# A change to a kernel

A Trainium2 kernel in Tile. Each change is traced through the code before it is run; then its result is given, and at the end why.

## The inputs

The reference program's inputs, by name, type and shape:

~~~text
x: float32 [128, 128, 256]
adj: float32 [128, 128, 128]
L0_gnn_w_se: float32 [3, 256]
L0_gnn_b_se: float32 [3]
L0_gnn_conv1_w: float32 [256, 256, 1]
L0_gnn_bn1_g: float32 [256]
L0_gnn_bn1_b: float32 [256]
L0_gnn_bn1_m: float32 [256]
L0_gnn_bn1_v: float32 [256]
L0_gnn_conv2_w: float32 [256, 256, 17]
L0_gnn_bn2_g: float32 [256]
L0_gnn_bn2_b: float32 [256]
L0_gnn_bn2_m: float32 [256]
L0_gnn_bn2_v: float32 [256]
L0_gnn_w_msg: float32 [256, 256]
L0_gnn_b_msg: float32 [256]
L0_gnn_w_ih: float32 [768, 512]
L0_gnn_b_ih: float32 [768]
L0_gnn_w_hh: float32 [768, 256]
L0_gnn_b_hh: float32 [768]
L1_gnn_W1: float32 [5, 256, 512]
L1_gnn_b1: float32 [5, 512]
L1_gnn_W2: float32 [5, 512, 256]
L1_gnn_b2: float32 [5, 256]
L1_gnn_fusion_w: float32 [5]
~~~

## The kernel

This version passes the check below. Parts that the changes do not touch are left out, as marked.

~~~python
from contextlib import ExitStack
import numpy as np
import concourse.bass as bass
import concourse.tile as tile
from concourse import mybir
from concourse._compat import with_exitstack
FP = mybir.dt.float32
AF = mybir.ActivationFunctionType
ALU = mybir.AluOpType
PSUM = bass.MemoryType.PSUM
DRAM = bass.MemoryType.DRAM
B, N, D = 128, 128, 256
TAPS, PAD = 17, 8
HID = 512
EPS = 1e-5
P = 128
GB = 4
NQ = B // GB
F = 48
OB = F - TAPS + 1
NB = N // OB
BG = P // NB
BQ = BG // GB
NBAT = B // BG
NF = F // 2 - 1
HB = NB // 2 * F
SB = 16
QS = SB // GB
NBLK = B // SB
GROUPS = [list(range(25)), list(range(9)), [0, 9, 10, 11, 12, 13, 14],
          [6, 7, 8, 12, 13, 14], [3, 4, 5, 9, 10, 11]]
NG = len(GROUPS)
SIZES = [len(g) for g in GROUPS]
OFFS = [sum(SIZES[:i]) for i in range(NG)]
NR = sum(SIZES)
NN = 25
RP = 64
WIDE = 32
def _runs():
    out = []
    for g, nodes in enumerate(GROUPS):
        i = 0
        while i < len(nodes):
            j = i
            while j + 1 < len(nodes) and nodes[j + 1] == nodes[j] + 1:
                j += 1
            out.append((OFFS[g] + i, nodes[i], j - i + 1))
            i = j + 1
    return out
# ... lines 50 to 118 left out
    at, o = {}, 0
    for name, a in parts.items():
        at[name] = (o, o + a.shape[1])
        o += a.shape[1]
    return np.concatenate(list(parts.values()), 1).astype(np.float32), at
CONSTS, CAT = _constants()
CFIRST = CAT["tap"][1]
VECS = [("bn1_g", 2), ("bn1_b", 2), ("bn1_m", 2), ("bn1_v", 2), ("bn2_g", 2), ("bn2_b", 2),
# ... lines 127 to 131 left out
NVEC = _o
class Lane:
    def __init__(self, programs, ahead=1, weight=1.0):
        self.waiting, self.ahead, self.weight = list(programs), ahead, weight
        self.running = []
        self.done = 0.0
    def fill(self, now):
        while self.waiting and len(self.running) < self.ahead:
            self.running.append([self.waiting.pop(0), now])
        return bool(self.running)
    def first(self):
        return min(self.running, key=lambda r: r[1])
class Order:
    def __init__(self):
        self.now = 0.0
    def run(self, *lanes, until=None):
        for lane in lanes:
            lane.done = 0.0
        while True:
            live = [lane for lane in lanes if lane.fill(self.now)]
            if not live or (until is not None and until not in live):
                return
            live.sort(key=lambda lane: lane.done / lane.weight)
            picks = [(lane, lane.first()) for lane in live]
            lane, r = next((p for p in picks if p[1][1] <= self.now),
                           min(picks, key=lambda p: p[1][1]))
            self.now = max(self.now, r[1])
            step = next(r[0], None)
            if step is None:
                lane.running.remove(r)
                continue
            self.now += step[0]
            lane.done += step[0]
            r[1] = self.now + step[1]
@with_exitstack
def kernel_body(ctx: ExitStack, tc: tile.TileContext, x, adj, consts, vecs, w_se, conv1_w,
# ... lines 168 to 170 left out
    dr = ctx.enter_context(tc.tile_pool(name="dr", bufs=1, space=DRAM))
    cp = ctx.enter_context(tc.tile_pool(name="cp", bufs=1))
    wp = ctx.enter_context(tc.tile_pool(name="wp", bufs=1))
    f2 = ctx.enter_context(tc.tile_pool(name="f2", bufs=2))
    pgat = ctx.enter_context(tc.tile_pool(name="pgat", bufs=3, space=PSUM))
    ptmp = ctx.enter_context(tc.tile_pool(name="ptmp", bufs=5, space=PSUM))
    hTd = [dr.tile([P, 2, 512], FP, name=f"hTd{q}") for q in range(NQ)]
    wfd = dr.tile([F, D, D], FP, name="wfd")
    xmd = [dr.tile([P, 2, 512], FP, name=f"xmd{q}") for q in range(BQ)]
    yd = [dr.tile([P, F, D], FP, name=f"yd{b}") for b in range(NBAT)]
    x1d = [dr.tile([SB, WIDE, D], FP, name=f"x1d{b}") for b in range(NBLK)]
    cst = cp.tile([P, CONSTS.shape[1]], FP, name="cst")
    nc.scalar.dma_start(out=cst[:, :CFIRST], in_=consts[:, :CFIRST])
    vec = cp.tile([P, NVEC], FP, name="vec")
    nc.scalar.dma_start(out=vec, in_=vecs)
    def c(name):
        a, b = CAT[name]
        return cst[:, a:b]
    def v(name, i=None):
        a, b = VAT[name]
        return vec[:, a:b] if i is None else vec[:, a + i:a + i + 1]
    ident = c("ident")
    fwd, inv = c("fwd"), c("inv")
    def weight(pool, src, shape, pattern, name, eng, **kw):
        t = pool.tile(shape, FP, name=name)
        eng.dma_start(out=t, in_=src.rearrange(pattern, p=P, **kw))
        return t
    c1w = wp.tile([P, 2, D], FP, name="c1w")
    wse = wp.tile([P, 2, 67], FP, name="wse")
    wmsg = wp.tile([P, 2, D], FP, name="wmsg")
    bmsg = cp.tile([P, D], FP, name="bmsg")
    def load_late():
        nc.sync.dma_start(out=wse, in_=w_se.rearrange("(k p) o -> p k o", p=P))
        nc.sync.dma_start(out=cst[:, CFIRST:], in_=consts[:, CFIRST:])
        nc.sync.dma_start(out=wmsg, in_=w_msg.rearrange("(k p) o -> p k o", p=P))
        nc.sync.dma_start(out=bmsg, in_=b_msg.partition_broadcast(P))
    scl, sft = {}, {}
    brz = cp.tile([P, 4], FP, name="brz")
    brow = cp.tile([P, D], FP, name="brow")
    wse9 = wp.tile([P, 2, WIDE], FP, name="wse9")
    embb = cp.tile([P, 4], FP, name="embb")
    emb = c("emb")
    def moments(src, tag):
        st = f2.tile([P, 4, 6], FP, tag=tag + "st", name="st")
        mv = f2.tile([P, 4, 2], FP, tag=tag + "mv", name="mv")
        rs = f2.tile([P, 4], FP, tag=tag + "rs", name="rs")
        for t in range(4):
            nc.vector.bn_stats(st[:, t], src[:, t])
            nc.vector.bn_aggr(mv[:, t], st[:, t])
        nc.vector.tensor_scalar(rs, mv[:, :, 1], EPS, None, op0=ALU.add)
        nc.gpsimd.tensor_tensor(rs, rs, c("mhalf")[:, :4], ALU.pow)
        return mv, rs
    def normalize(dst, src, mv, rs):
        for t in range(4):
            nc.vector.tensor_scalar(dst[:, t], src[:, t], mv[:, t, 0:1], rs[:, t:t + 1],
                                    op0=ALU.subtract, op1=ALU.mult)
    def fold():
        s = cp.tile([P, 4], FP, name="s_bn")
        t = cp.tile([P, 4], FP, name="t_bn")
# ... lines 230 to 238 left out
        prow = ptmp.tile([P, 4, P], FP, tag="tmp", name="prow")
        wide = tw.tile([P, 4, P], FP, tag="wide", name="wide", bufs=1)
# ... lines 241 to 252 left out
        for slot, (i, k) in ((0, (0, 0)), (1, (0, 1)), (3, (1, 1)), (4, (1, 0))):
# ... lines 254 to 267 left out
    def fold_embedding():
        nc.vector.memset(wse9, 0.0)
        for role in range(3):
            nc.vector.tensor_copy(wse9[:, :, 3 * role:3 * role + 3], wse[:, :, :3])
        pbs = ptmp.tile([P, 512], FP, tag="tmp", name="pbs")
        nc.tensor.matmul(pbs[:, :1], c("sel"), v("b_se"), start=True, stop=True)
        bse = cp.tile([P, 1], FP, name="bse")
        nc.vector.tensor_copy(bse, pbs[:, :1])
        nc.vector.scalar_tensor_tensor(embb, emb[:, 4:8], bse, emb[:, 8:12],
                                       op0=ALU.mult, op1=ALU.add)
        yield 1.5, 0.0
    lab = ExitStack()
    ab = lab.enter_context(tc.tile_pool(name="ab", bufs=2, side="right"))
    xf = lab.enter_context(tc.tile_pool(name="xf", bufs=1, side="right"))
    LATE = {}
    X = xf.tile([P, 2, F, P], FP, name="X")
    XA, MOM, LOADED = {}, {}, set()
    A_DONE, B_DONE, G_DONE, C_DONE = set(), set(), {-1}, set()
    def load_x(t, q):
        for j in range(GB):
            nc.sync.dma_start(out=t[j * WIDE:(j + 1) * WIDE],
                              in_=x[q * GB + j].rearrange("(t n) c -> n t c", n=WIDE))
    def load_xa(q):
        LOADED.add(q)
        XA[q] = ab.tile([P, 4, D], FP, tag="xa", name=f"xa{q}")
        load_x(XA[q], q)
    def stage_a(q):
        while q // BQ and q // BQ - 1 not in B_DONE:
            yield 0.0, 1.0
        for n in range(q, min(q + 2, NQ)):
            if n not in LOADED:
                load_xa(n)
        if q not in MOM:
            MOM[q] = moments(XA[q], "a")
            normalize(XA[q], XA[q], *MOM[q])
            yield 0.0, 6.0
        xn = XA.pop(q)
        nxt = q + 1 if (q + 1) % BQ else None
        hT = ab.tile([P, 2, 512], FP, tag="hTa", name=f"hTa{q}", bufs=1)
        for cc in range(2):
            ph = ptmp.tile([P, 4, GB, WIDE], FP, tag="tmp", name=f"ph{q}_{cc}")
            for t in range(4):
                nc.tensor.transpose(ph[:, t].rearrange("p j n -> p (j n)"),
                                    xn[:, t, cc * P:(cc + 1) * P], ident)
            nc.scalar.activation(
                hT[:, cc].rearrange("p (j t n) -> p t j n", j=GB, t=4), ph, AF.Relu)
        yield 0.9, 1.5
        if q + 2 < NQ:
            load_xa(q + 2)
        nc.gpsimd.dma_start(out=hTd[q], in_=hT)
        h1 = ab.tile([P, GB, D], FP, tag="h1", name=f"h1{q}", bufs=1)
        for h in range(2):
            pc = ptmp.tile([P, 2, D], FP, tag="tmp", name=f"pc{q}_{h}")
            for i in range(2):
                for k in range(2):
                    nc.tensor.matmul(pc[:, i], hT[:, k, (2 * h + i) * N:(2 * h + i + 1) * N],
                                     c1w[:, k], start=(k == 0), stop=(k == 1))
            s = slice(2 * h, 2 * h + 2)
            nc.vector.tensor_tensor(h1[:, s], pc, brow[:, None, :].to_broadcast([P, 2, D]),
                                    ALU.add)
            nc.scalar.activation(h1[:, s], h1[:, s], AF.Relu)
            if h and nxt:
                MOM[nxt] = moments(XA[nxt], "a")
            yield 1.75, 1.6 * h
        for h in range(2):
            for k in range(2):
                pf = ptmp.tile([P, 2, D], FP, tag="tmp", name=f"pf{q}_{k}_{h}")
                for i in range(2):
                    nc.tensor.matmul(pf[:, i, :F * NB], h1[:, 2 * h + i, k * P:(k + 1) * P],
                                     fwd, start=True, stop=True)
                g0 = (q % BQ * GB + 2 * h) * NB
                dst = X[:, k, :, g0:g0 + 2 * NB].rearrange("p f (g b) -> p f g b", b=NB)
                src = pf[:, :, :F * NB].rearrange("p g (f b) -> p f g b", b=NB)
                if (k, h) == (0, 0):
                    nc.vector.tensor_copy(dst, src)
                else:
                    nc.scalar.activation(dst, src, AF.Copy)
            if h and nxt:
                normalize(XA[nxt], XA[nxt], *MOM[nxt])
            yield 1.3, 1.5 * h
        A_DONE.add(q)
    mid = ExitStack()
    tw = mid.enter_context(tc.tile_pool(name="tw", bufs=2))
    wts = []
    def load_taps(n, *engines):
        wt = tw.tile([P, 16, D], FP, tag="wt", name=f"wt{n}", bufs=4)
        src = conv2_w.rearrange("(r n i) t o -> n t r i o", r=4, n=4)[n]
        for r in range(4):
            engines[r % len(engines)].dma_start(out=wt[32 * r:32 * r + 16], in_=src[:16, r])
        engines[0].dma_start(out=wt[16::32], in_=src[16])
        wts.append(wt)
    def tap_weights():
        yield 0.0, 0.0
        for n in range(4):
# ... lines 362 to 364 left out
            for m in range(8):
                if m % 4 == 0:
                    ws = tw.tile([P, 2, 8, D], FP, tag="ws", name=f"ws{n}_{m}")
                pws = [ptmp.tile([P, 2, D], FP, tag="tmp", name=f"pw{n}_{m}_{h}")
# ... lines 369 to 383 left out
        wg = ctx.enter_context(tc.tile_pool(name="wg", bufs=1, reuse_waits="tile"))
        LATE["wrz"] = wg.tile([P, 7, 3, D], FP, name="wrz")
        LATE["wn"] = wg.tile([P, 7, 2, P], FP, name="wn")
        LATE["whn"] = wg.tile([P, 2, D], FP, name="whn")
        LATE["io"] = ctx.enter_context(tc.tile_pool(name="io", bufs=2, reuse_waits="tile"))
        LATE["fr"] = ctx.enter_context(tc.tile_pool(name="fr", bufs=1, reuse_waits="tile"))
        LATE["xf"] = lab.enter_context(
            tc.tile_pool(name="xw", bufs=3, side="right", reuse_waits="tile"))
    def stage_b(bat):
        while not all(q in A_DONE for q in range(bat * BQ, (bat + 1) * BQ)):
            yield 0.0, 0.5
        while "xf" not in LATE:
            yield 0.0, 0.5
        if bat == 0:
            yield 0.0, 12.0
        WF, xf = {}, LATE["xf"]
        def load_w(f):
            w = WF[f] = xf.tile([P, 2, 3, D], FP, tag="wf", name=f"wf{bat}_{f}")
            for k in range(2):
                nc.sync.dma_start(out=w[:, k, :2], in_=wfd[f::NF + 1, k * P:(k + 1) * P]
                                  .rearrange("s p o -> p s o"))
        XS = {}
        def add(f):
            XS[f] = xf.tile([P, 2, P], FP, tag="xs", name=f"xs{bat}_{f}", bufs=2)
            nc.gpsimd.tensor_tensor(XS[f], X[:, :, 2 * f], X[:, :, 2 * f + 1], ALU.add)
            nc.gpsimd.tensor_tensor(WF[f][:, :, 2], WF[f][:, :, 0], WF[f][:, :, 1], ALU.add)
        def product(ps, xk, f, s):
            for k in range(2):
                nc.tensor.matmul(ps, xk(k), WF[f][:, k, s], start=(k == 0), stop=(k == 1))
        for f in range(2):
            load_w(f)
        yield 0.0, 4.0
        late = None
        for f in range(NF + 1):
            if f + 2 <= NF:
                load_w(f + 2)
            if f < NF:
                add(f + 1)
            y = xf.tile([P, 2, D], FP, tag="y", name=f"y{bat}_{f}")
            pa = ptmp.tile([P, 2, D], FP, tag="tmp", name=f"pa{bat}_{f}")
            for s in range(2):
                product(pa[:, s], lambda k: X[:, k, 2 * f + s], f, s)
            if f == 0:
                nc.vector.tensor_copy(y, pa)
            else:
                pac = xf.tile([P, 2, D], FP, tag="pac", name=f"pac{bat}_{f}", bufs=2)
                nc.scalar.activation(pac, pa, AF.Copy)
                pb = ptmp.tile([P, D], FP, tag="tmp", name=f"pb{bat}_{f}")
                xs = XS.pop(f)
                product(pb, lambda k: xs[:, k], f, 2)
                nc.vector.tensor_sub(y[:, 0], pac[:, 0], pac[:, 1])
                nc.vector.tensor_add(pac[:, 0], pac[:, 0], pac[:, 1])
                nc.vector.tensor_sub(y[:, 1], pb, pac[:, 0])
            WF.pop(f)
            if late is not None:
                nc.gpsimd.dma_start(out=yd[bat][:, 2 * f - 2:2 * f], in_=late)
            late = y
            yield 1.7 if f == 0 else 2.6, 1.0
        nc.gpsimd.dma_start(out=yd[bat][:, F - 2:F], in_=late)
        B_DONE.add(bat)
    IN, IN2, X1, N_DONE = {}, {}, {}, set()
    def load_n(q):
        hT = LATE["io"].tile([P, 2, 512], FP, tag="hT", name=f"hT{q}")
        nc.sync.dma_start(out=hT, in_=hTd[q])
        ad = LATE["io"].tile([P, GB, N], FP, tag="adj", name=f"adj{q}")
        nc.sync.dma_start(out=ad, in_=adj[q * GB:(q + 1) * GB].rearrange("b n m -> n b m"))
        return hT, ad
    TH = {}
    def sums(name, q, x):
        t = LATE["fr"].tile([P, 4, D], FP, tag=name, name=f"{name}{q}")
        nc.vector.tensor_sub(t[:, 0], x[:, 0, D:], x[:, 0, :D])
        nc.vector.tensor_sub(t[:, 1], x[:, 1, D:], t[:, 0])
        nc.vector.tensor_sub(t[:, 2], x[:, 1, D:], x[:, 0, D:])
        nc.vector.tensor_sub(t[:, 3], t[:, 1], x[:, 1, :D])
        return t
    def load_yt(q, h):
        if q < NQ and q // BQ in B_DONE:
            IN2[q, h] = LATE["io"].tile([HB, GB, D], FP, tag="yt", name=f"yt{q}_{h}")
            x0 = (q % BQ * 2 + h) * GB
            nc.sync.dma_start(
                out=IN2[q, h],
                in_=yd[q // BQ].rearrange("(x b) f c -> (b f) x c", b=NB // 2)[:, x0:x0 + GB])
    def neighbours(q, hT, ad, xm):
        pse = ptmp.tile([P, 512], FP, tag="tmp", name=f"pse{q}")
# ... lines 468 to 471 left out
        ef = LATE["fr"].tile([P, 4, N], FP, tag="ef", name=f"ef{q}")
        for i in range(4):
            if i % 2 == 0:
                nc.vector.tensor_scalar(ef[:, i], pse[:, :N], emb[:, i:i + 1], embb[:, i:i + 1],
                                        op0=ALU.mult, op1=ALU.add)
            else:
                nc.scalar.activation(ef[:, i], pse[:, :N], AF.Identity, scale=emb[:, i:i + 1],
                                     bias=embb[:, i:i + 1])
        lr = LATE["fr"].tile([P, 2, N], FP, tag="lr", name=f"lr{q}")
# ... lines 481 to 483 left out
        for h in range(2):
            pm = ptmp.tile([P, 2, D], FP, tag="tmp", name=f"pm{q}_{h}")
            for i in range(2):
                j = 2 * h + i
                for k in range(2):
                    nc.tensor.matmul(pm[:, i], hT[:, k, j * N:(j + 1) * N], wmsg[:, k],
                                     start=(k == 0), stop=(k == 1))
            msg = LATE["fr"].tile([P, 2, D], FP, tag=f"msg{h}", name=f"msg{q}_{h}")
            nc.vector.tensor_tensor(msg, pm, bmsg[:, None, :].to_broadcast([P, 2, D]), ALU.add)
            nc.scalar.activation(msg, msg, AF.Relu)
            msgs.append(msg)
            yield 1.75, 0.0
        pds = [ptmp.tile([P, 2, N], FP, tag="tmp", name=f"pd{q}_{j}") for j in range(GB)]
        aT = LATE["fr"].tile([P, GB, N], FP, tag="aT", name=f"aT{q}")
        for j in range(GB):
            rows = slice(j * WIDE, (j + 1) * WIDE)
            nc.tensor.matmul(pds[j][:, 0], lr[rows, 0], lr[rows, 1], start=True, stop=True)
        for j in range(GB):
            nc.tensor.transpose(pds[j][:, 1], ad[:, j], ident)
        for j in range(GB):
            nc.scalar.activation(aT[:, j], pds[j][:, 0], AF.Exp)
            nc.vector.tensor_mul(aT[:, j], aT[:, j], pds[j][:, 1])
        yield 0.9, 3.0
        for h in range(2):
            px = ptmp.tile([P, 2, 2, N], FP, tag="tmp", name=f"px{q}_{h}")
            for i in range(2):
                for dc in range(2):
                    nc.tensor.matmul(px[:, dc, i], msgs[h][:, i, dc * P:(dc + 1) * P],
                                     aT[:, 2 * h + i], start=True, stop=True)
            nc.vector.tensor_copy(xm[:, :, h * 256:(h + 1) * 256],
                                  px.rearrange("p d i n -> p d (i n)"))
            yield 0.9, 0.0
    def early(q):
        while q not in A_DONE:
            yield 0.0, 0.5
        if q not in IN:
            IN[q] = load_n(q)
            yield 0.0, 6.0
        hT, ad = IN.pop(q)
        if q + 1 < BQ and q + 1 in A_DONE:
            IN[q + 1] = load_n(q + 1)
        xm = LATE["fr"].tile([P, 2, 512], FP, tag="xnmp", name=f"xnmp{q}", bufs=2)
        yield from neighbours(q, hT, ad, xm)
        nc.gpsimd.dma_start(out=xmd[q], in_=xm)
    def stage_n(q):
        if q < BQ:
            hT = LATE["io"].tile([P, 2, 512], FP, tag="hT", name=f"hT{q}")
            nc.sync.dma_start(out=hT, in_=hTd[q])
            xm = LATE["fr"].tile([P, 2, 512], FP, tag="xnmp", name=f"xms{q}", bufs=2)
            nc.sync.dma_start(out=xm, in_=xmd[q])
            yield 0.0, 4.0
        else:
            while q not in A_DONE:
                yield 0.0, 1.0
            hT, ad = load_n(q)
            yield 0.0, 4.0
            xm = LATE["fr"].tile([P, 2, 512], FP, tag="xnmp", name=f"xnmp{q}", bufs=2)
            yield from neighbours(q, hT, ad, xm)
        IN[q] = hT, xm
    def stage_c(q):
        while not (q - 1 in G_DONE and q in IN):
            yield 0.0, 0.5
        hT, xm = IN.pop(q)
        while q // BQ not in B_DONE:
            yield 0.0, 1.0
        if (q, 0) not in IN2:
            load_yt(q, 0)
            load_yt(q, 1)
            yield 0.0, 6.0
        fr = LATE["fr"]
        th = TH.pop(q) if q in TH else sums("th", q, hT)
        xc = fr.tile([P, 2, 512], FP, tag="xc", name=f"xc{q}")
        for h in range(2):
            yt = IN2.pop((q, h))
            s = slice(h * D, (h + 1) * D)
            pc = ptmp.tile([P, 2, D], FP, tag="tmp", name=f"pi{q}_{h}")
            for co in range(2):
                for a in range(GB):
                    nc.tensor.matmul(pc[:, co, a * 64:(a + 1) * 64], yt[:, a, co * P:(co + 1) * P],
                                     inv[:HB], start=True, stop=True)
            for co in range(2):
                nc.vector.scalar_tensor_tensor(xc[:, co, s], pc[:, co], scl["bn2"][:, co:co + 1],
# ... lines 566 to 571 left out
        def factor(i, x, t):
            return ((x[:, 0, :D], x[:, 1, :D], x[:, 1, D:])[i] if i < 3
                    else t[:, (3, 0, 1, 2)[i - 3]])
        def part(ps, w, i, xs, first, last):
            n = [(m, o) for m in range(w.shape[3] // P) for o in xs]
            for j, (m, (k, x, t)) in enumerate(n):
                nc.tensor.matmul(ps[:, m], w[:, i, k, m * P:(m + 1) * P], factor(i, x, t),
                                 start=first and j == 0, stop=last and j == len(n) - 1)
        def product(w, i, xs):
            ps = bank(w, i)
            part(ps, w, i, xs, True, True)
            return ps
        def bank(w, i):
            return pgat.tile([P, w.shape[3] // P, D], FP, tag="gat", name=f"p{w.shape[3]}{q}_{i}")
        def sigmoid(dst, src, b):
            for m in range(2):
                nc.scalar.activation(dst[:, m], src[:, m], AF.Sigmoid, bias=brz[:, b + m:b + m + 1])
        xs = [(0, hT, None), (2, xm, None), (1, xc, None)]
        r = fr.tile([P, 2, 512], FP, tag="r", name=f"r{q}")
        u2 = fr.tile([P, 2, D], FP, tag="u2", name=f"u2{q}")
        u3 = fr.tile([P, 2, D], FP, tag="u3", name=f"u3{q}")
        r1, r2 = r[:, :, :D], r[:, :, D:]
        ps = [bank(wrz, i) for i in range(2)]
        for i in range(2):
            part(ps[i], wrz, i, xs[:2], True, False)
            yield 1.75, 0.0
        for i in range(2):
            part(ps[i], wrz, i, xs[2:], False, True)
        nc.scalar.activation(u2, ps[0], AF.Copy)
        nc.vector.tensor_tensor(r1, u2, ps[1], ALU.add)
        sigmoid(r1, r1, 0)
        tm = sums("tm", q, xm)
        yield 1.75, 0.0
        nc.scalar.activation(r2, product(wrz, 2, xs), AF.Copy)
        tcs = sums("tc", q, xc)
        yield 2.6, 0.0
# ... lines 608 to 614 left out
        yield 2.6, 0.0
        while q and q - 1 not in C_DONE:
            yield 0.0, 0.5
        z = fr.tile([P, 2, 512], FP, tag="z", name=f"z{q}")
# ... lines 619 to 623 left out
        xt = LATE["io"].tile([P, 4, D], FP, tag="xt", name=f"xt{q}", bufs=1)
# ... lines 625 to 628 left out
        for dc in range(2):
            pg = pgat.tile([P, 512], FP, tag="gat", name=f"pg{q}_{dc}")
            for k in range(2):
                nc.tensor.matmul(pg, whn[:, k, dc * P:(dc + 1) * P], hT[:, k],
                                 start=(k == 0), stop=(k == 1))
            nc.vector.scalar_tensor_tensor(r[:, dc], pg, v("b_hh", 4 + dc), r[:, dc],
                                           op0=ALU.add, op1=ALU.mult)
            if dc and q + 1 in IN:
                TH[q + 1] = sums("th", q + 1, IN[q + 1][0])
            yield 1.75, 0.0
        xs = [(1, xm, tm), (0, xc, tcs)]
        u2 = fr.tile([P, 2, D], FP, tag="u2", name=f"v2{q}")
        u3 = fr.tile([P, 1, D], FP, tag="u3", name=f"v3{q}")
        v1, v2 = u2[:, 0:1], u2[:, 1:2]
        r11, r12, r21, r22 = r[:, 0:1, :D], r[:, 0:1, D:], r[:, 1:2, :D], r[:, 1:2, D:]
        nc.scalar.activation(v1, product(wn, 0, xs), AF.Copy)
        yield 0.87, 0.2
        nc.vector.tensor_tensor(v2, v1, product(wn, 5, xs), ALU.add)
# ... lines 647 to 662 left out
        for dc in (1, 0):
            nc.scalar.activation(r[:, dc], r[:, dc], AF.Tanh, bias=v("b_ih", 4 + dc))
            d = fr.tile([P, 512], FP, tag=f"u{2 + dc}", name=f"d{q}_{dc}")
            nc.gpsimd.tensor_sub(d, hT[:, dc], r[:, dc])
            nc.gpsimd.tensor_mul(d, d, z[:, dc])
            pat = "p (j t n) -> p t j n"
            nc.gpsimd.tensor_add(z[:, dc].rearrange("p (t j n) -> p t j n", t=4, j=GB),
                                 d.rearrange(pat, j=GB, t=4),
                                 r[:, dc].rearrange(pat, j=GB, t=4))
        G_DONE.add(q)
        yield 0.87, 9.0
        direct = X1.get(q // QS)
        for h in range(2):
            po = ptmp.tile([P, 2, D], FP, tag="tmp", name=f"po{q}_{h}")
            for i in range(2):
                t = 2 * h + i
                for dc in (1, 0):
                    nc.tensor.transpose(po[:, i, dc * P:(dc + 1) * P],
                                        z[:, dc, t * P:(t + 1) * P], ident)
            if h == 0 and direct is not None:
                nc.vector.tensor_add(direct[:, q % QS], xt[:, 0], po[:, 0])
                nc.vector.tensor_add(xt[:, 1], xt[:, 1], po[:, 1])
            else:
                nc.vector.tensor_add(xt[:, 2 * h:2 * h + 2], xt[:, 2 * h:2 * h + 2], po)
        yield 0.9, 1.5
        for j in range(GB):
            rows = xt[j * WIDE:(j + 1) * WIDE]
            g = q * GB + j
            if direct is None:
                nc.gpsimd.dma_start(out=x1d[g // SB][g % SB], in_=rows[:, 0])
            nc.gpsimd.dma_start(out=out[g, WIDE:].rearrange("(t n) c -> n t c", n=WIDE),
                                in_=rows[:, 1:4])
        C_DONE.add(q)
    S, B1_DONE, P_DONE, Y_DONE = {}, set(), set(), set()
    def setup_1():
        while NBAT - 1 not in B_DONE:
            yield 0.0, 1.0
        lab.close()
        pool = S["pool"] = ctx.enter_context(
            tc.tile_pool(name="l1", bufs=1, side="right", reuse_waits="tile"))
        S["pool2"] = ctx.enter_context(
            tc.tile_pool(name="l2", bufs=2, side="right", reuse_waits="tile"))
        b2s = pool.tile([NG, D], FP, name="b2s")
        nc.sync.dma_start(out=b2s, in_=b2)
        fus = pool.tile([P, NG], FP, name="fus")
        nc.sync.dma_start(out=fus, in_=fusion_w.partition_broadcast(P))
        for n in range(2):
            load_w1(n)
        S["w2"] = weight(pool, W2, [P, 5, 4, D], "g (k p) o -> p g k o", "w2", nc.sync)
        S["ac"] = [pool.tile([P, SB // 2, RP], FP, name=f"ac{i}") for i in range(2)]
        r4 = S["r4"] = [pool.tile([P, QS, GB, NR], FP, name=f"r4{i}") for i in range(2)]
        S["yz"] = pool.tile([P, 2, SB, RP], FP, name="yz")
        S["b1"] = pool.tile([NN, SB, RP], FP, name="b1")
        for t in (*r4, S["yz"], S["b1"]):
            nc.gpsimd.memset(t, 0.0)
        yield 0.0, 12.0
        fmx = pool.tile([P, 1], FP, name="fmx")
        nc.vector.reduce_max(fmx, fus, axis=mybir.AxisListType.X)
        nc.vector.tensor_scalar(fus, fus, fmx, None, op0=ALU.subtract)
        nc.scalar.activation(fus, fus, AF.Exp)
        fsm = pool.tile([P, 1], FP, name="fsm")
        nc.vector.reduce_sum(fsm, fus, axis=mybir.AxisListType.X)
        nc.vector.reciprocal(fsm, fsm)
        nc.vector.tensor_scalar(fus, fus, fsm, None, op0=ALU.mult)
        nc.vector.tensor_mul(fus, fus, c("grp"))
        wrow = pool.tile([P, 1], FP, name="wrow")
        nc.vector.reduce_sum(wrow, fus, axis=mybir.AxisListType.X)
        s2w = S["s2w"] = pool.tile([P, 2 * WIDE], FP, name="s2w")
        nc.vector.tensor_scalar(s2w, c("s2"), wrow, None, op0=ALU.mult)
        b2row = S["b2row"] = pool.tile([P, D], FP, name="b2row")
        pb2 = ptmp.tile([P, 512], FP, tag="tmp", name="pb2")
        nc.tensor.matmul(pb2[:, :D], c("grpt")[:NG], b2s, start=True, stop=True)
        nc.vector.tensor_copy(b2row, pb2[:, :D])
        last = NBLK - 1
        X1[last] = S["pool2"].tile([P, QS, D], FP, tag="x1l", name=f"x1_{last}", bufs=1)
        P_DONE.add(-1)
        B1_DONE.add(-1)
        Y_DONE.add(-1)
        yield 0.5, 0.0
    def load_w1(n):
        if n < NBLK * NG:
            S["w1", n] = S["pool"].tile([P, 2, HID], FP, tag="w1", name=f"w1_{n}", bufs=2)
            nc.sync.dma_start(out=S["w1", n], in_=W1[n % NG].rearrange("(k p) o -> p k o", p=P))
    def rows_of_x(blk, wait=True):
        ready = all(q in C_DONE for q in range(blk * QS, (blk + 1) * QS))
        if blk in S or not (wait or ready and blk - 1 in Y_DONE):
            return
        while not (all(q in C_DONE for q in range(blk * QS, (blk + 1) * QS))
                   and blk - 1 in Y_DONE):
            yield 0.0, 0.5
        if blk not in X1:
            load_x1(blk)
            yield 0.0, 6.0
        pool2 = S["pool2"]
        x1h = S[blk] = pool2.tile([P, QS, D], FP, tag="x1h", name=f"x1h{blk}", bufs=1)
        normalize(x1h, X1[blk], *moments(X1[blk], "b"))
        nc.gpsimd.tensor_scalar(x1h, x1h, 0.0, None, op0=ALU.max)
        yield 0.0, 8.0 if wait else 0.0
    def load_x1(blk):
        X1[blk] = S["pool2"].tile([P, QS, D], FP, tag="x1", name=f"x1_{blk}")
        for j in range(GB):
            nc.sync.dma_start(out=X1[blk][j * WIDE:(j + 1) * WIDE],
                              in_=x1d[blk].rearrange("(q j) n c -> j n q c", j=GB)[j])
    def prepare(blk):
        while not (blk - 1 in P_DONE and blk - 2 in {-2, *B1_DONE}):
            yield 0.0, 1.0
        pool, pool2, b1 = S["pool"], S["pool2"], S["b1"]
        ac, r4 = S["ac"][blk % 2], S["r4"][blk % 2]
        aj = pool2.tile([NN, SB, NN], FP, tag="aj", name=f"aj{blk}")
        nc.sync.dma_start(out=aj, in_=adj[blk * SB:(blk + 1) * SB, :NN, :NN]
                          .rearrange("b n m -> n b m"))
        if blk not in X1 and all(q in C_DONE for q in range(blk * QS, (blk + 1) * QS)):
            load_x1(blk)
        yield 0.0, 4.0
        for r, n, w in _runs():
            nc.gpsimd.tensor_tensor(b1[:, :, r:r + w], aj[:, :, n:n + w],
                                    ident[:NN, None, n:n + w].to_broadcast([NN, SB, w]),
                                    ALU.add)
        dg = pool2.tile([NN, SB, NG], FP, tag="dg", name=f"dg{blk}")
        for g in range(NG):
            nc.vector.reduce_sum(dg[:, :, g], b1[:, :, OFFS[g]:OFFS[g] + SIZES[g]],
                                 axis=mybir.AxisListType.X)
        yield 0.0, 7.0
        pa = ptmp.tile([P, SB // 2, RP], FP, tag="tmp", name=f"pa{blk}")
        for p in range(SB // 2):
            nc.tensor.matmul(pa[:, p], b1[:, 2 * p:2 * p + 2, :].rearrange("n s r -> n (s r)"),
                             c("et")[:NN, :RP], start=True, stop=True)
        nc.vector.tensor_mul(ac, pa, c("same")[:, None, :].to_broadcast([P, SB // 2, RP]))
        pdg = ptmp.tile([P, SB // 2, 2, NG], FP, tag="tmp", name=f"pdg{blk}")
        nc.tensor.matmul(pdg.rearrange("p a s g -> p (a s g)"), c("et")[:NN],
                         dg.rearrange("n b g -> n (b g)"), start=True, stop=True)
        dsel = pool.tile([P, SB // 2, 2 * NG], FP, tag="dsel", name=f"dsel{blk}")
        nc.vector.tensor_mul(dsel, pdg.rearrange("p a s g -> p a (s g)"),
                             c("sgrp")[:, None, :].to_broadcast([P, SB // 2, 2 * NG]))
        dm = pool.tile([P, SB // 2], FP, tag="dm", name=f"dm{blk}")
        zo = pool.tile([P, SB // 2], FP, tag="zo", name=f"zo{blk}")
        nc.vector.reduce_sum(dm, dsel, axis=mybir.AxisListType.X)
        nc.vector.tensor_scalar(zo, dm, 0.0, None, op0=ALU.is_equal)
        nc.vector.tensor_add(dm, zo, dm)
        nc.gpsimd.tensor_tensor(dm, dm, c("mhalf"), ALU.pow)
        nc.gpsimd.tensor_mul(zo, zo, dm)
        nc.gpsimd.tensor_sub(dm, dm, zo)
        yield 2.0, 3.0
        yield from rows_of_x(blk, wait=False)
        dd = pool.tile([P, SB // 2, RP], FP, tag="dd", name=f"dd{blk}")
        nc.vector.tensor_mul(dd, c("diag")[:, None, :].to_broadcast([P, SB // 2, RP]),
                             dm[:, :, None].to_broadcast([P, SB // 2, RP]))
        nc.vector.tensor_mul(ac, ac, dm[:, :, None].to_broadcast([P, SB // 2, RP]))
        yield 0.0, 3.0
        pg = ptmp.tile([P, SB // 2, RP], FP, tag="tmp", name=f"pg{blk}")
        nc.tensor.matmul(pg, c("ones2"), dd, start=True, stop=True)
        nc.vector.tensor_mul(ac, ac, pg)
        yield 0.9, 2.0
        pr4 = ptmp.tile([P, QS, 2, RP], FP, tag="tmp", name=f"pr4{blk}")
        nc.tensor.matmul(pr4.rearrange("p q a r -> p (q a) r"), c("e4"), ac,
                         start=True, stop=True)
        for j in range(GB):
            s = slice(j * WIDE, (j + 1) * WIDE)
            nc.vector.tensor_copy(r4[s, :, j, :], pr4[s, :, j // 2, :NR])
        yield 0.9, 0.0
        yield from rows_of_x(blk)
        P_DONE.add(blk)
    def block(blk):
        while not (blk in P_DONE and blk - 1 in B1_DONE):
            yield 0.0, 0.5
        pool, yz, b2row, s2w = S["pool"], S["yz"], S["b2row"], S["s2w"]
        w2, ac, r4 = S["w2"], S["ac"][blk % 2], S["r4"][blk % 2]
        x1, x1h = X1.pop(blk), S.pop(blk)
        for q in range(QS):
            py = ptmp.tile([P, 2, GB, NR], FP, tag="tmp", name=f"py{blk}_{q}")
            for cc in range(2):
                nc.tensor.matmul(py[:, cc], x1h[:, q, cc * P:(cc + 1) * P],
                                 r4[:, q].rearrange("p j r -> p (j r)"), start=True, stop=True)
            nc.vector.tensor_copy(yz[:, 0, q * GB:(q + 1) * GB, :NR], py[:, 0])
            nc.scalar.activation(yz[:, 1, q * GB:(q + 1) * GB, :NR], py[:, 1], AF.Copy)
            yield 0.75, 0.0 if q < QS - 1 else 1.5
        Y_DONE.add(blk)
        hs = {}
        def first(g):
            n, o = SIZES[g], OFFS[g]
            w1 = S.pop(("w1", blk * NG + g))
            hh = hs[g] = pool.tile([P, 4, SB, n], FP, tag="hh0" if g == 0 else "hh",
                                   name=f"hh{blk}_{g}", bufs=1 if g == 0 else 2)
            for m in range(4):
                ph = ptmp.tile([P, SB, n], FP, tag="tmp", name=f"ph1{blk}_{g}_{m}")
                for k in range(2):
                    nc.tensor.matmul(ph, w1[:, k, m * P:(m + 1) * P],
                                     yz[:, k, :, o:o + n], start=(k == 0), stop=(k == 1))
                nc.scalar.activation(hh[:, m], ph, AF.Relu, bias=v("b1", g * 4 + m))
        def second(g):
            n, o = SIZES[g], OFFS[g]
            for cc in range(2):
                pz = ptmp.tile([P, SB, n], FP, tag="tmp", name=f"pz1{blk}_{g}_{cc}")
                for m in range(4):
                    nc.tensor.matmul(pz, w2[:, g, m, cc * P:(cc + 1) * P], hs[g][:, m],
                                     start=(m == 0), stop=(m == 3))
                nc.vector.tensor_copy(yz[:, cc, :, o:o + n], pz)
        for g in range(NG + 1):
            if g < NG:
                first(g)
                yield 5.5 if g == 0 else 1.95, 0.0
            if g:
                second(g - 1)
                yield 5.5 if g == 1 else 1.95, 0.0 if g < NG else 1.0
            if g < NG:
                load_w1(blk * NG + g + 2)
        zts = {}
        def turn(q):
            pz = ptmp.tile([P, 2, D], FP, tag="tmp", name=f"pzt{blk}_{q}")
            for a in range(2):
                for cc in range(2):
                    b0 = q * GB + 2 * a
                    nc.tensor.transpose(
                        pz[:, a, cc * P:(cc + 1) * P],
                        yz[:, cc, b0:b0 + 2, :].rearrange("p s r -> p (s r)"), ident)
            zt = zts[q] = pool.tile([P, 2, D], FP, tag="zt", name=f"zt{blk}_{q}", bufs=3)
            nc.scalar.activation(zt, pz, AF.Copy)
        def gather(q):
            zt = zts[q]
            pg2 = ptmp.tile([P, 2, D], FP, tag="tmp", name=f"pg2{blk}_{q}")
            for a in range(2):
                for s in range(2):
                    rows = slice(s * RP, (s + 1) * RP)
                    nc.tensor.matmul(pg2[rows, a], ac[rows, 2 * q + a], zt[rows, a],
                                     start=True, stop=True)
            nc.vector.tensor_tensor(zt, pg2, b2row[:, None, :].to_broadcast([P, 2, D]), ALU.add)
            nc.scalar.activation(zt, zt, AF.Relu)
        def fuse(q):
            zt = zts.pop(q)
            pf = ptmp.tile([P, D], FP, tag="tmp", name=f"pfu{blk}_{q}")
            for a in range(2):
                nc.tensor.matmul(pf[a * 2 * WIDE:(a + 1) * 2 * WIDE], s2w, zt[:, a],
                                 start=True, stop=True)
            nc.vector.tensor_add(x1[:, q], x1[:, q], pf)
        for what, q in ((turn, 0), (turn, 1), (turn, 2), (gather, 0), (gather, 1), (fuse, 0),
                        (turn, 3), (gather, 2), (fuse, 1), (gather, 3), (fuse, 2), (fuse, 3)):
            what(q)
            if (what, q) == (gather, QS - 1):
                B1_DONE.add(blk)
            yield {turn: 0.45, gather: 0.9, fuse: 0.5}[what], 0.5
        for j in range(GB):
            nc.gpsimd.dma_start(
                out=out[blk * SB:(blk + 1) * SB, :WIDE].rearrange("(q j) n c -> j n q c", j=GB)[j],
                in_=x1[j * WIDE:(j + 1) * WIDE])
    order = Order()
    load_xa(0)
    load_taps(0, nc.sync, nc.gpsimd, nc.scalar)
    nc.scalar.dma_start(out=c1w, in_=conv1_w.rearrange("(k p) o -> p k o", p=P))
    load_xa(1)
    fold()
    load_taps(1, nc.sync, nc.gpsimd)
    load_taps(2, nc.sync, nc.gpsimd)
    begin = Lane([stage_a(q) for q in range(BQ)], weight=1.5)
    beside = Lane([tap_weights(), fold_embedding()] + [early(q) for q in range(BQ)])
    order.run(begin, beside, until=begin)
    beside.waiting.insert(-5, fold_gates())
    order.run(Lane([stage_b(0)]), beside)
    first, second = [], [setup_1()]
    for bat in range(1, NBAT):
        first += [stage_a(q) for q in range(bat * BQ, (bat + 1) * BQ)] + [stage_b(bat)]
    for blk in range(NBLK):
        second += [prepare(blk), block(blk)]
    groups = Lane([stage(q) for q in range(NQ) for stage in (stage_n, stage_c)], ahead=2)
    side = Lane(first, weight=0.5)
    order.run(groups, side, until=side)
    order.run(groups, Lane(second, ahead=2, weight=0.4))
def _columns(a):
    return a.reshape(-1, P).T
def kernel(**inputs):
    import concourse.bacc as _bacc
    from concourse.bass_utils import run_bass_kernel_spmd as _run
    i0 = {k[len("L0_gnn_"):]: np.asarray(a) for k, a in inputs.items() if k.startswith("L0_gnn_")}
    i1 = {k[len("L1_gnn_"):]: np.asarray(a) for k, a in inputs.items() if k.startswith("L1_gnn_")}
    w_se = np.zeros((D, 67), np.float32)
    vecs = np.zeros((P, NVEC), np.float32)
    for n, _ in VECS:
        a, b = VAT[n]
        if n == "b_se":
            for k in (0, 32, 64):
                vecs[k:k + 3, a] = i0[n]
                w_se[:, k:k + 3] = i0["w_se"].T
        else:
            vecs[:, a:b] = _columns((i0[n] if n in i0 else i1[n]).reshape(-1))
    arrays = {
        "x": np.asarray(inputs["x"]), "adj": np.asarray(inputs["adj"]), "consts": CONSTS,
        "vecs": vecs, "w_se": w_se, "conv1_w": i0["conv1_w"][:, :, 0].T,
        "conv2_w": i0["conv2_w"].transpose(1, 2, 0), "w_msg": i0["w_msg"].T, "b_msg": i0["b_msg"],
        "w_ih": i0["w_ih"].T, "w_hh": i0["w_hh"].T, "W1": i1["W1"], "W2": i1["W2"],
        "b2": i1["b2"], "fusion_w": i1["fusion_w"],
    }
    arrays = {f"in_{k}": np.ascontiguousarray(a) for k, a in arrays.items()}
    nc = _bacc.Bacc("TRN2", target_bir_lowering=False, num_devices=1)
    args = [nc.dram_tensor(k, a.shape, mybir.dt.from_np(a.dtype), kind="ExternalInput").ap()
            for k, a in arrays.items()]
    args.append(nc.dram_tensor("out", (B, N, D), FP, kind="ExternalOutput").ap())
    with tile.TileContext(nc) as tc:
        kernel_body(tc, *args)
    r = _run(nc, [arrays], core_ids=[0])
    return r.results[0]["out"]
~~~

## The check

Each version is built for the chip and then run in the instruction-level simulator with its race detector on. The run must end, and the outputs must be finite and agree with the reference within bounds. A version can fail by a data race, a semaphore race, a deadlock, NaN or inf, wrong values, a read of memory that it has not written, or a refusal by the build. The simulator fills memory that was never written with NaN and refuses most reads of bytes that still belong to an earlier tile. Tile gives a tile its slot at its first write; tiles of one tag take their slots in the order in which the code first writes them, while other ready work may be reordered; a deadlock over slots is found when the kernel is built.

## Change 1, to the kernel above

~~~diff
--- before.py
+++ after.py
@@ -693,7 +693,7 @@
             nc.gpsimd.dma_start(out=out[g, WIDE:].rearrange("(t n) c -> n t c", n=WIDE),
                                 in_=rows[:, 1:4])
         C_DONE.add(q)
-    S, B1_DONE, P_DONE, Y_DONE = {}, set(), set(), set()
+    S, B1_DONE, F_DONE, P_DONE, Y_DONE = {}, set(), set(), set(), set()
     def setup_1():
         while NBAT - 1 not in B_DONE:
             yield 0.0, 1.0
@@ -708,10 +708,10 @@
         nc.sync.dma_start(out=fus, in_=fusion_w.partition_broadcast(P))
         for n in range(2):
             load_w1(n)
-        S["w2"] = weight(pool, W2, [P, 5, 4, D], "g (k p) o -> p g k o", "w2", nc.sync)
-        S["ac"] = [pool.tile([P, SB // 2, RP], FP, name=f"ac{i}") for i in range(2)]
+            load_w2(n)
+        S["ac"] = [pool.tile([P, SB // 2, RP], FP, name=f"ac{i}") for i in range(3)]
         r4 = S["r4"] = [pool.tile([P, QS, GB, NR], FP, name=f"r4{i}") for i in range(2)]
-        S["yz"] = pool.tile([P, 2, SB, RP], FP, name="yz")
+        S["yz"] = pool.tile([P, 2, 2 * SB, RP], FP, name="yz")
         S["b1"] = pool.tile([NN, SB, RP], FP, name="b1")
         for t in (*r4, S["yz"], S["b1"]):
             nc.gpsimd.memset(t, 0.0)
@@ -740,15 +740,17 @@
         Y_DONE.add(-1)
         yield 0.5, 0.0
     def load_w1(n):
-        if n < NBLK * NG:
+        if n < NBLK // 2 * NG:
             S["w1", n] = S["pool"].tile([P, 2, HID], FP, tag="w1", name=f"w1_{n}", bufs=2)
             nc.sync.dma_start(out=S["w1", n], in_=W1[n % NG].rearrange("(k p) o -> p k o", p=P))
+    def load_w2(n):
+        if n < NBLK // 2 * NG:
+            S["w2", n] = S["pool"].tile([P, 4, D], FP, tag="w2", name=f"w2_{n}", bufs=2)
+            nc.sync.dma_start(out=S["w2", n], in_=W2[n % NG].rearrange("(k p) o -> p k o", p=P))
     def rows_of_x(blk, wait=True):
-        ready = all(q in C_DONE for q in range(blk * QS, (blk + 1) * QS))
-        if blk in S or not (wait or ready and blk - 1 in Y_DONE):
+        if blk in S or not (wait or x1_there(blk) and blk - 1 in Y_DONE):
             return
-        while not (all(q in C_DONE for q in range(blk * QS, (blk + 1) * QS))
-                   and blk - 1 in Y_DONE):
+        while not (x1_there(blk) and blk - 1 in Y_DONE):
             yield 0.0, 0.5
         if blk not in X1:
             load_x1(blk)
@@ -758,20 +760,24 @@
         normalize(x1h, X1[blk], *moments(X1[blk], "b"))
         nc.gpsimd.tensor_scalar(x1h, x1h, 0.0, None, op0=ALU.max)
         yield 0.0, 8.0 if wait else 0.0
+    def x1_there(blk):
+        return (all(q in C_DONE for q in range(blk * QS, (blk + 1) * QS))
+                and blk - 2 in {-2, -1, *F_DONE})
     def load_x1(blk):
         X1[blk] = S["pool2"].tile([P, QS, D], FP, tag="x1", name=f"x1_{blk}")
         for j in range(GB):
             nc.sync.dma_start(out=X1[blk][j * WIDE:(j + 1) * WIDE],
                               in_=x1d[blk].rearrange("(q j) n c -> j n q c", j=GB)[j])
     def prepare(blk):
-        while not (blk - 1 in P_DONE and blk - 2 in {-2, *B1_DONE}):
+        while not (blk - 1 in P_DONE and blk - 2 in {-2, *Y_DONE}
+                   and blk - 3 in {-3, -2, *B1_DONE}):
             yield 0.0, 1.0
         pool, pool2, b1 = S["pool"], S["pool2"], S["b1"]
-        ac, r4 = S["ac"][blk % 2], S["r4"][blk % 2]
+        ac, r4 = S["ac"][blk % 3], S["r4"][blk % 2]
         aj = pool2.tile([NN, SB, NN], FP, tag="aj", name=f"aj{blk}")
         nc.sync.dma_start(out=aj, in_=adj[blk * SB:(blk + 1) * SB, :NN, :NN]
                           .rearrange("b n m -> n b m"))
-        if blk not in X1 and all(q in C_DONE for q in range(blk * QS, (blk + 1) * QS)):
+        if blk not in X1 and x1_there(blk):
             load_x1(blk)
         yield 0.0, 4.0
         for r, n, w in _runs():
@@ -822,88 +828,113 @@
         yield 0.9, 0.0
         yield from rows_of_x(blk)
         P_DONE.add(blk)
-    def block(blk):
-        while not (blk in P_DONE and blk - 1 in B1_DONE):
+    def blocks(sb):
+        pair = (2 * sb, 2 * sb + 1)
+        while not (pair[0] in P_DONE and pair[0] - 1 in B1_DONE):
             yield 0.0, 0.5
         pool, yz, b2row, s2w = S["pool"], S["yz"], S["b2row"], S["s2w"]
-        w2, ac, r4 = S["w2"], S["ac"][blk % 2], S["r4"][blk % 2]
-        x1, x1h = X1.pop(blk), S.pop(blk)
-        for q in range(QS):
-            py = ptmp.tile([P, 2, GB, NR], FP, tag="tmp", name=f"py{blk}_{q}")
-            for cc in range(2):
-                nc.tensor.matmul(py[:, cc], x1h[:, q, cc * P:(cc + 1) * P],
-                                 r4[:, q].rearrange("p j r -> p (j r)"), start=True, stop=True)
-            nc.vector.tensor_copy(yz[:, 0, q * GB:(q + 1) * GB, :NR], py[:, 0])
-            nc.scalar.activation(yz[:, 1, q * GB:(q + 1) * GB, :NR], py[:, 1], AF.Copy)
-            yield 0.75, 0.0 if q < QS - 1 else 1.5
-        Y_DONE.add(blk)
         hs = {}
-        def first(g):
+        def aggregate(blk):
+            while blk not in P_DONE:
+                yield 0.0, 0.5
+            x1h, r4 = S.pop(blk), S["r4"][blk % 2]
+            for q in range(QS):
+                b0 = blk % 2 * SB + q * GB
+                py = ptmp.tile([P, 2, GB, NR], FP, tag="tmp", name=f"py{blk}_{q}")
+                for cc in range(2):
+                    nc.tensor.matmul(py[:, cc], x1h[:, q, cc * P:(cc + 1) * P],
+                                     r4[:, q].rearrange("p j r -> p (j r)"), start=True, stop=True)
+                nc.vector.tensor_copy(yz[:, 0, b0:b0 + GB, :NR], py[:, 0])
+                nc.scalar.activation(yz[:, 1, b0:b0 + GB, :NR], py[:, 1], AF.Copy)
+                yield 0.75, 0.0 if q < QS - 1 else 1.5
+            Y_DONE.add(blk)
+        def first(g, half=None):
             n, o = SIZES[g], OFFS[g]
-            w1 = S.pop(("w1", blk * NG + g))
-            hh = hs[g] = pool.tile([P, 4, SB, n], FP, tag="hh0" if g == 0 else "hh",
-                                   name=f"hh{blk}_{g}", bufs=1 if g == 0 else 2)
+            bs = slice(0, 2 * SB) if half is None else slice(half * SB, (half + 1) * SB)
+            nb = bs.stop - bs.start
+            w1 = S["w1", sb * NG + g]
+            hh = hs[g] = pool.tile([P, 4, nb, n], FP, tag="hh0" if g == 0 else "hh",
+                                   name=f"hh{sb}_{g}_{half}", bufs=1 if g == 0 else 2)
             for m in range(4):
-                ph = ptmp.tile([P, SB, n], FP, tag="tmp", name=f"ph1{blk}_{g}_{m}")
+                ph = ptmp.tile([P, nb, n], FP, tag="tmp", name=f"ph1{sb}_{g}_{m}_{half}")
                 for k in range(2):
                     nc.tensor.matmul(ph, w1[:, k, m * P:(m + 1) * P],
-                                     yz[:, k, :, o:o + n], start=(k == 0), stop=(k == 1))
+                                     yz[:, k, bs, o:o + n], start=(k == 0), stop=(k == 1))
                 nc.scalar.activation(hh[:, m], ph, AF.Relu, bias=v("b1", g * 4 + m))
-        def second(g):
+            if half != 0:
+                load_w1(sb * NG + g + 2)
+            return 0.0137 * nb * n, 0.0
+        def second(g, half=None):
             n, o = SIZES[g], OFFS[g]
+            bs = slice(0, 2 * SB) if half is None else slice(half * SB, (half + 1) * SB)
+            w2 = S["w2", sb * NG + g]
             for cc in range(2):
-                pz = ptmp.tile([P, SB, n], FP, tag="tmp", name=f"pz1{blk}_{g}_{cc}")
+                pz = ptmp.tile([P, bs.stop - bs.start, n], FP, tag="tmp",
+                               name=f"pz1{sb}_{g}_{cc}_{half}")
                 for m in range(4):
-                    nc.tensor.matmul(pz, w2[:, g, m, cc * P:(cc + 1) * P], hs[g][:, m],
+                    nc.tensor.matmul(pz, w2[:, m, cc * P:(cc + 1) * P], hs[g][:, m],
                                      start=(m == 0), stop=(m == 3))
-                nc.vector.tensor_copy(yz[:, cc, :, o:o + n], pz)
-        for g in range(NG + 1):
-            if g < NG:
-                first(g)
-                yield 5.5 if g == 0 else 1.95, 0.0
-            if g:
-                second(g - 1)
-                yield 5.5 if g == 1 else 1.95, 0.0 if g < NG else 1.0
-            if g < NG:
-                load_w1(blk * NG + g + 2)
+                nc.vector.tensor_copy(yz[:, cc, bs, o:o + n], pz)
+            if half != 0:
+                load_w2(sb * NG + g + 2)
+            return 0.0137 * (bs.stop - bs.start) * n, 0.0
+        yield from aggregate(pair[0])
+        yield first(0, 0)
+        yield from aggregate(pair[1])
+        yield second(0, 0)
+        yield first(0, 1)
+        yield first(1)
+        yield second(0, 1)
+        for g in range(2, NG):
+            yield first(g)
+            yield second(g - 1)
+        yield second(NG - 1)[0], 1.0
         zts = {}
         def turn(q):
-            pz = ptmp.tile([P, 2, D], FP, tag="tmp", name=f"pzt{blk}_{q}")
+            pz = ptmp.tile([P, 2, D], FP, tag="tmp", name=f"pzt{sb}_{q}")
             for a in range(2):
                 for cc in range(2):
                     b0 = q * GB + 2 * a
                     nc.tensor.transpose(
                         pz[:, a, cc * P:(cc + 1) * P],
                         yz[:, cc, b0:b0 + 2, :].rearrange("p s r -> p (s r)"), ident)
-            zt = zts[q] = pool.tile([P, 2, D], FP, tag="zt", name=f"zt{blk}_{q}", bufs=3)
+            zt = zts[q] = pool.tile([P, 2, D], FP, tag="zt", name=f"zt{sb}_{q}", bufs=3)
             nc.scalar.activation(zt, pz, AF.Copy)
         def gather(q):
-            zt = zts[q]
-            pg2 = ptmp.tile([P, 2, D], FP, tag="tmp", name=f"pg2{blk}_{q}")
+            zt, ac = zts[q], S["ac"][pair[q // QS] % 3]
+            pg2 = ptmp.tile([P, 2, D], FP, tag="tmp", name=f"pg2{sb}_{q}")
             for a in range(2):
                 for s in range(2):
                     rows = slice(s * RP, (s + 1) * RP)
-                    nc.tensor.matmul(pg2[rows, a], ac[rows, 2 * q + a], zt[rows, a],
+                    nc.tensor.matmul(pg2[rows, a], ac[rows, 2 * (q % QS) + a], zt[rows, a],
                                      start=True, stop=True)
             nc.vector.tensor_tensor(zt, pg2, b2row[:, None, :].to_broadcast([P, 2, D]), ALU.add)
             nc.scalar.activation(zt, zt, AF.Relu)
+            if q % QS == QS - 1:
+                B1_DONE.add(pair[q // QS])
         def fuse(q):
-            zt = zts.pop(q)
-            pf = ptmp.tile([P, D], FP, tag="tmp", name=f"pfu{blk}_{q}")
+            zt, blk = zts.pop(q), pair[q // QS]
+            x1 = X1[blk]
+            pf = ptmp.tile([P, D], FP, tag="tmp", name=f"pfu{sb}_{q}")
             for a in range(2):
                 nc.tensor.matmul(pf[a * 2 * WIDE:(a + 1) * 2 * WIDE], s2w, zt[:, a],
                                  start=True, stop=True)
-            nc.vector.tensor_add(x1[:, q], x1[:, q], pf)
-        for what, q in ((turn, 0), (turn, 1), (turn, 2), (gather, 0), (gather, 1), (fuse, 0),
-                        (turn, 3), (gather, 2), (fuse, 1), (gather, 3), (fuse, 2), (fuse, 3)):
+            nc.vector.tensor_add(x1[:, q % QS], x1[:, q % QS], pf)
+            if q % QS == QS - 1:
+                for j in range(GB):
+                    nc.gpsimd.dma_start(
+                        out=out[blk * SB:(blk + 1) * SB, :WIDE]
+                        .rearrange("(q j) n c -> j n q c", j=GB)[j],
+                        in_=X1[blk][j * WIDE:(j + 1) * WIDE])
+                del X1[blk]
+                F_DONE.add(blk)
+        steps = [(turn, 0), (turn, 1)]
+        for q in range(2 * QS):
+            steps += [(turn, q + 2)] * (q + 2 < 2 * QS) + [(gather, q)]
+            steps += [(fuse, q - 1)] * (q > 0)
+        for what, q in steps + [(fuse, 2 * QS - 1)]:
             what(q)
-            if (what, q) == (gather, QS - 1):
-                B1_DONE.add(blk)
             yield {turn: 0.45, gather: 0.9, fuse: 0.5}[what], 0.5
-        for j in range(GB):
-            nc.gpsimd.dma_start(
-                out=out[blk * SB:(blk + 1) * SB, :WIDE].rearrange("(q j) n c -> j n q c", j=GB)[j],
-                in_=x1[j * WIDE:(j + 1) * WIDE])
     order = Order()
     load_xa(0)
     load_taps(0, nc.sync, nc.gpsimd, nc.scalar)
@@ -920,8 +951,8 @@
     first, second = [], [setup_1()]
     for bat in range(1, NBAT):
         first += [stage_a(q) for q in range(bat * BQ, (bat + 1) * BQ)] + [stage_b(bat)]
-    for blk in range(NBLK):
-        second += [prepare(blk), block(blk)]
+    for sb in range(NBLK // 2):
+        second += [prepare(2 * sb), prepare(2 * sb + 1), blocks(sb)]
     groups = Lane([stage(q) for q in range(NQ) for stage in (stage_n, stage_c)], ahead=2)
     side = Lane(first, weight=0.5)
     order.run(groups, side, until=side)
~~~

### Trace

1. The hunks, in order.
   - New set `F_DONE`.
   - Setup: resident `w2` becomes tag "w2" with 2 slots. `ac` goes from 2 tiles to 3. `yz` goes from 16 to 32 samples.
   - `load_w1` and `load_w2` are limited to `NBLK // 2 * NG` = 20 loads.
   - `x1_there` gates x1 loads on `F_DONE`. `prepare` waits on `Y_DONE` and `B1_DONE`, with `ac` taken modulo 3.
   - `blocks(sb)` handles two blocks: `aggregate`, halves of group 0, full-width groups 1 to 4, and eight turn/gather/fuse steps on tag "zt" (3 slots).
   - The `second` lane becomes prepare, prepare, blocks.

2. Shapes. SIZES are 25, 9, 7, 6, 6, so NR = 53. Group 0 runs by half: 16*25 = 400 fp32 columns. Group 1 runs full: 32*9 = 288. Both stay under the 512 fp32 of a bank, which the Trainium skill's PSUM page gives as the limit of one matmul output. The operand `yz[:, k, bs, o:o + n]` has the same form as before. `turn` reaches b0 = 7*4+2 = 30, samples 30 and 31, inside 32. Columns 53 to 63 of `yz` come from the setup memset over the whole tile, and no later line writes them.

3. Weight streams. Setup loads w1_0, w1_1, w2_0 and w2_1. `first(0, 0)` loads nothing; `first(0, 1)` loads w1_2 after the last read of w1_0. `first(1)` loads w1_3, and g = 4 of sb 0 loads w1_6, which is group 1 of sb 1. `second(0, 1)` likewise loads w2_2 after the last read of w2_0. For sb = 3, g = 2 loads index 19 and g = 3 asks for 20, which is refused. `W2[n % NG]` with "(k p) o -> p k o" is the old layout for one group. Each replacement follows the last reader in the code, so neither tag asks for a third live tile.

4. Group order and `hh`. hh0 has one slot: `first(0, 0)`, `second(0, 0)`, then `first(0, 1)`, `second(0, 1)`; the first half is consumed before `hs[0]` is replaced. Tag "hh": hh1, hh2, `second(1)`, hh3, `second(2)`, hh4. At most two are live. `first(0, 1)` reads samples 16 to 31 after `aggregate(pair[1])`, and `second(0, 0)` overwrites only samples 0 to 15 of columns 0 to 24, already read by `first(0, 0)`. `first(1)` reads columns 25 to 33, untouched by group 0.

5. Can the generators stall? With `ahead=2`, prepare(0) and prepare(1) run first, and prepare(1) waits for 0 in `P_DONE`. When prepare(0) ends, blocks(0) joins. It aggregates block 0 and adds 0 to `Y_DONE`, which releases `rows_of_x(1)`. It then waits inside `aggregate(1)` until prepare(1) ends. Next prepare(2) runs beside blocks(0): Y_DONE has 0, B1_DONE has -1, and its x1 waits for F_DONE 0, added at fuse 3. Prepare(3) needs Y_DONE 2, which blocks(1) gives; blocks(1) joins once blocks(0) has ended. Last trip: prepare(7) needs F_DONE 5 from blocks(2), already past, and Y_DONE 6 from blocks(3). No circle forms.

6. Reuse of fixed tiles. `r4[blk % 2]` is rewritten after blk-2 is in `Y_DONE`, that is, after its aggregate reads. `ac[blk % 3]` is rewritten after blk-3 is in `B1_DONE`, set after gather 3 or 7. For block 4, slot 1 held block 1, and B1_DONE 1 comes after gather(7) of sb 0. `gather` indexes `ac` by `pair[q // QS] % 3` and `2 * (q % QS) + a`, at most 7 of 8. The `yz` of sb 1 is written after B1_DONE 1, hence after turn(7).

7. x1 and x1h. Tag "x1" has two slots. Block 2 is loaded after F_DONE 0, added behind the output DMAs of block 0. Block 7 uses tag "x1l", first written by `direct[:, q % QS]` for q = 28 to 31, before `x1_there(7)` holds. x1h has one slot and needs blk-1 in `Y_DONE`, after the popped tile's reads. `X1[blk]` stays until fuse 3 or 7, then is deleted.

8. Does tag "zt" deadlock? The steps are turn 0, turn 1, turn 2, gather 0, turn 3, gather 1, fuse 0, turn 4, gather 2, fuse 1. At turn 3 the tiles zt0, zt1 and zt2 hold all three slots, and zt0 is last read by fuse 0, two steps later in the code. So the Copy into zt3 must wait for something written after it.

9. Following that wait: fuse 0's matmul needs zt0 after gather 0's Relu, which precedes turn 3. It also needs a "tmp" bank after pz3 and pg2_1. pg2_1 needs zt1, already copied, and `ac`. Neither needs zt3 or any instruction that follows from it. Of five "tmp" slots only pz3 stays held by the delayed Copy; four circulate, even for tiles of the group lane in between. The Copy takes its slot at its write, and other ready work may pass it, so fuse 0 runs, zt0 is released, and zt3 is written. At turn 4 the same holds with fuse 1, whose inputs are zt1 and a "tmp" bank. The last turn is 7, waiting for fuse 4; gather 5 does not need zt7. The dependence costs time but has no cycle.

10. Space. Changes per partition: w2 20480 to 8192, ac +2048, yz +8192, hh 4608 to 9216; net +2560. The new l1 is about 76416 bytes and l2 20224, together 96640. The right-side pools they replace held X 49152, ab 16384 and xw 30720, together 96256. The excess is about 384 bytes. The left side cannot be summed, since `_constants`, VECS and parts of `fold` are left out; a refusal stays possible.

11. Engines and ordering. `aggregate` copies PSUM by vector and scalar as before; the new DMAs are on sync and gpsimd between DRAM and SBUF. GpSimd touches no PSUM. Tile derives waits for all the tiles involved, and each new reader follows its writer in the code.

12. Weighing. No wrong index or missing write was found. The riskiest new access is the Copy into zt3, closed by fuse 0 depending on nothing after it; second comes the 384 bytes of space that cannot be checked. The forecast is that the version passes.

Verdict before the run: it passes the check (chance of passing: 73 in 100).

### Result

The version deadlocked.

~~~text
DeadlockException: Deadlock detected!
Tile yt25_0_11687 (needed by I-11688, InstDMACopy from kernel.py::463) is waiting for a slot of tag 'yt' of pool 'io' (bufs=2); all of that tag's slots are held by yt24_0_11334, yt24_1_11349.
Tile zt0_4_11558 (needed by I-11559, InstActivation from kernel.py::902) is waiting for a slot of tag 'zt' of pool 'l1' (bufs=3); all of that tag's slots are held by zt0_1_11472, zt0_2_11496, zt0_3_11522.
Tile pg20_2_11581 (needed by I-11582, InstMatmult from kernel.py::909) is waiting for a slot of tag 'tmp' of pool 'ptmp' (bufs=5); all of that tag's slots are held by pd24_0_11560, pd24_1_11561, pd24_2_11562, pd24_3_11563, pzt0_4_11553.
If the tiles on a line above must be live at the same time, raise bufs= for their tag or give some of them another tag.
  line 989, in kernel: with tile.TileContext(nc) as tc:
~~~

## Trying a fix

The message shows three blocked writers. The Copy into zt0_4 (turn 4) waits for one of zt0_1 to zt0_3. The oldest, zt0_1, is released by fuse 1, which the new `steps` list places after turn 4 and gather 2. Gather 2 needs a "tmp" bank for pg20_2, but pd24_0 to pd24_3 and pzt0_4 hold all five. The Copy itself holds pzt0_4. The pd24 banks need the Exp activations that follow that Copy on the scalar engine and evidently do not pass it, contrary to step 9. The yt25_0 line is likely a consequence, its readers of yt24 standing behind the blocked matmul. A repair must write fuse q - 1 before turn q + 2, as the old order did. A fourth "zt" slot would cost 2048 bytes per partition, and step 10 leaves space in doubt.

~~~diff
--- before.py
+++ after.py
@@ -931,6 +931,6 @@
         steps = [(turn, 0), (turn, 1)]
         for q in range(2 * QS):
-            steps += [(turn, q + 2)] * (q + 2 < 2 * QS) + [(gather, q)]
-            steps += [(fuse, q - 1)] * (q > 0)
+            steps += [(gather, q)] + [(fuse, q - 1)] * (q > 0)
+            steps += [(turn, q + 2)] * (q + 2 < 2 * QS)
         for what, q in steps + [(fuse, 2 * QS - 1)]:
             what(q)
~~~

At turn q + 2 only zt q and zt q + 1 remain live, so the third slot's last reader, fuse q - 1, already stands before the Copy. Every q from 0 to 7 is still turned, gathered and fused once, and turn 7 precedes gather 6 and gather 7, so `B1_DONE` still follows all reads of `yz`. No bytes are added. A later fault hidden by the deadlock remains a risk; the other new tags keep their releases ahead of their replacements. Chance of passing: 85 in 100.

The patched version passed the check.

The pass shows that writing fuse q - 1 before turn q + 2 removes the deadlock; it does not show the queue positions. That the Exp activations stand behind the Copy is inferred from the holders in the message. The "must" before the patch is too strong, since a fourth "zt" slot would also take away the wait of turn q + 2 for fuse q - 1; that version was not built. The patch cures the fault and gives up only the earlier placing of the turns; it was not run on a chip. The forecast's "`B1_DONE` still follows all reads of `yz`" holds for the pair's second block: gather 3 adds the first before turns 5, 6 and 7, but `blocks` waits only for the second.

## Why change 1 failed

The rule that decides the case comes from the message: a tile waits until a slot of its tag is free. A release written after the waiting instruction is safe only if nothing on its way needs that instruction or a slot held up by it. Before the change tag "zt" had no such release, since `(fuse, 0), (turn, 3)` put the last reader of the old tile ahead of the Copy.

On a chip. The build stops while the instructions are being ordered, so no program exists and nothing reaches a chip.

The trace in hindsight. Step 8 found the right place: the Copy waits for a `fuse` written after it. Step 9 closed it wrongly with "Of five "tmp" slots only pz3 stays held by the delayed Copy; four circulate, even for tiles of the group lane in between."

It assumed, without checking, that the group lane's tiles free themselves independently of the stalled Copy. The printed line `pds = [ptmp.tile([P, 2, N], FP, tag="tmp", name=f"pd{q}_{j}") for j in range(GB)]` takes the four that step 9 left over. All four are read by a scalar Exp, on the same engine as the waiting `nc.scalar.activation(zt, pz, AF.Copy)`, and the `yield` after each step lets `neighbours` fall between turn and gather.

Step 9 also relied on "other ready work may pass it", which the Exp activations evidently did not do. Its "At turn 4 the same holds with fuse 1, whose inputs are zt1 and a "tmp" bank" is where the run stopped: gather 2 stands between turn 4 and fuse 1, and its own "tmp" bank was not to be had. Step 12 repeated that closure. Turn 3 has the same kind of wait, yet its tile appears in the message as a holder, so that one got through; whether the cycle closes depends on what is interleaved.

To carry over. When a tile's first write must wait for a reader written later, list every slot needed on the way to that reader, and count what the waiting instruction's source and any interleaved work can hold of them together. Then check whether the release of those slots can depend on the waiting instruction, through data, through another slot or through its place on an engine.
